# A change to a kernel

A Trainium2 kernel in raw Bass for eight cores. Each change is traced through the code before it is run; then its result is given, and at the end why.

## The inputs

From the reference program:

~~~python
kernel_name = 'mk_adaln_d1_jaxref_1024_bcaef6'
def setup_inputs(seed: int = 0):
    np.random.seed(seed)
    _w = jnp.asarray
    def _L0_attn_setup():
        import jax, jax.numpy as jnp
        import numpy as np
        B, S, H = (8, 1024, 1024)
        HEADS = 8
        HD = H // HEADS
        LAMBDA_INIT = 0.8
        LN_EPS = 1e-05
        key = jax.random.key(seed)
        ks = jax.random.split(key, 16)
        xavier = float(np.sqrt(6.0 / (H + H)))
        inp = {'hidden_states': jax.random.normal(ks[0], (B, S, H), dtype=jnp.float32), 'Wq': jax.random.uniform(ks[1], (H, H), jnp.float32, -xavier, xavier), 'bq': jnp.zeros((H,), jnp.float32), 'Wk': jax.random.uniform(ks[2], (H, H), jnp.float32, -xavier, xavier), 'bk': jnp.zeros((H,), jnp.float32), 'Wv': jax.random.uniform(ks[3], (H, H), jnp.float32, -xavier, xavier), 'bv': jnp.zeros((H,), jnp.float32), 'Wo': jax.random.uniform(ks[4], (H, H), jnp.float32, -xavier, xavier), 'bo': jnp.zeros((H,), jnp.float32), 'lambda_q1': 0.02 * jax.random.normal(ks[5], (HD,), jnp.float32), 'lambda_k1': 0.02 * jax.random.normal(ks[6], (HD,), jnp.float32), 'lambda_q2': 0.02 * jax.random.normal(ks[7], (HD,), jnp.float32), 'lambda_k2': 0.02 * jax.random.normal(ks[8], (HD,), jnp.float32), 'ln_w': jnp.ones((H,), jnp.float32), 'ln_b': jnp.zeros((H,), jnp.float32)}
        return inp
    _L0_attn_in = _L0_attn_setup()
    def _L0_ffn_setup():
        import jax, jax.numpy as jnp
        import numpy as np
        N_EMBD = 1024
        N_STATE = 4096
        key = jax.random.key(seed)
        k_x, k_w1, k_b1, k_w2, k_b2 = jax.random.split(key, 5)
        x = jax.random.normal(k_x, (4, 2048, N_EMBD), dtype=jnp.float32)
        w1 = jax.random.normal(k_w1, (N_EMBD, N_STATE), dtype=jnp.float32) * (1.0 / np.sqrt(N_EMBD))
        b1 = jax.random.normal(k_b1, (N_STATE,), dtype=jnp.float32) * 0.02
        w2 = jax.random.normal(k_w2, (N_STATE, N_EMBD), dtype=jnp.float32) * (1.0 / np.sqrt(N_STATE))
        b2 = jax.random.normal(k_b2, (N_EMBD,), dtype=jnp.float32) * 0.02
        return {'x': x, 'w1': w1, 'b1': b1, 'w2': w2, 'b2': b2}
    _L0_ffn_in = _L0_ffn_setup()
    _L0_c = _w((lambda *s: np.random.randn(*s).astype(np.float32) * 0.05)(8, 1024))
    _L0_wmod = _w((lambda *s: np.random.randn(*s).astype(np.float32) * 0.05)(1024, 6 * 1024) * (1024 ** -0.5))
    _d = {
        "L0_attn_hidden_states": _L0_attn_in["hidden_states"],
        "L0_attn_Wq": _L0_attn_in["Wq"],
        "L0_attn_bq": _L0_attn_in["bq"],
        "L0_attn_Wk": _L0_attn_in["Wk"],
        "L0_attn_bk": _L0_attn_in["bk"],
        "L0_attn_Wv": _L0_attn_in["Wv"],
        "L0_attn_bv": _L0_attn_in["bv"],
        "L0_attn_Wo": _L0_attn_in["Wo"],
        "L0_attn_bo": _L0_attn_in["bo"],
        "L0_attn_lambda_q1": _L0_attn_in["lambda_q1"],
        "L0_attn_lambda_k1": _L0_attn_in["lambda_k1"],
        "L0_attn_lambda_q2": _L0_attn_in["lambda_q2"],
        "L0_attn_lambda_k2": _L0_attn_in["lambda_k2"],
        "L0_attn_ln_w": _L0_attn_in["ln_w"],
        "L0_attn_ln_b": _L0_attn_in["ln_b"],
        "L0_ffn_w1": _L0_ffn_in["w1"],
        "L0_ffn_b1": _L0_ffn_in["b1"],
        "L0_ffn_w2": _L0_ffn_in["w2"],
        "L0_ffn_b2": _L0_ffn_in["b2"],
        "L0_c": _L0_c,
        "L0_wmod": _L0_wmod,
    }
    _x0 = _d["L0_attn_hidden_states"]
    _d["L0_attn_hidden_states"] = jax.random.normal(jax.random.fold_in(jax.random.key(seed), 1), (8, 4096, 1024), dtype=_x0.dtype)
    del _x0
    return _d
~~~

## The kernel

This version passes the check below. Parts that the changes do not touch are left out, as marked.

~~~python
import itertools
import numpy as np
from contextlib import ExitStack
import concourse.bass as bass
import concourse.mybir as mybir
from concourse.bass_utils import run_bass_kernel_spmd
F32 = mybir.dt.float32
BF16 = mybir.dt.bfloat16
AF = mybir.ActivationFunctionType
ALU = mybir.AluOpType
AXX = mybir.AxisListType.X
B, S, H, HEADS, HD, FF = 8, 4096, 1024, 8, 128, 4096
NT = S // 128
KT = H // 128
MT = FF // 128
CW = 512
NC = S // CW
QCW = 1024
NQC = S // QCW
NSEG = HEADS * NQC
NG = NSEG * NT
EPS = 1e-5
ISQ = float(1.0 / np.sqrt(HD))
LAMBDA_INIT = 0.8
OUT_SCALE = 1.0 - LAMBDA_INIT
NEG_HALF_LN_HD = float(-0.5 * np.log(HD))
R0 = 16512
RV = R0 + 65536
RW = RV + 33024
SL = [RW + 32768, RW + 49152, RW + 65536]
EX = SL[2] + 16384
AO = EX + 6144
SQ = AO + 4096
STG = SQ + 2048
CN = STG + 16384
C_C, C_BQ, C_BK, C_LNW, C_LNB, C_B1, C_L = 0, 8, 16, 24, 32, 40, 72
ORDER = [(h, qc) for h in range(6) for qc in range(NQC)]
ORDER += [(h, qc) for qc in range(NQC) for h in (6, 7)]
AVJ = [(0, 0), (0, 129), (0, 258), (1, 0), (1, 129), (1, 258), (2, 0), (2, 129)]
LAG = 3
class Waits:
    def __init__(self, engine):
        self.engine = engine
        self.passed = {}
    def wait_ge(self, sem, value):
        if self.passed.get(sem.name, 0) < value:
            self.engine.wait_ge(sem, value)
            self.passed[sem.name] = value
def use(atoms, after, before=()):
    return list(before), list(atoms), list(after)
def proj_use(h, c, w, after):
    return use([[("proj", h, c, w, kt)] for kt in range(KT)], [("proj_out", h, c, w)] + after)
def proj_uses(h, between):
    for c in range(NC):
        yield proj_use(h, c, 0, [] if c else [("square", h, c, 0)])
        if c:
            yield use([[("norm", h, c - 1)]], [("norm_out", h, c - 1), ("square", h, c, 0)])
        yield proj_use(h, c, 1, [("square", h, c, 1)])
        yield from between.get(c, ())
    yield use([[("norm", h, NC - 1)]], [("norm_out", h, NC - 1), ("bound_a", h)])
def bound_uses(h):
    yield use([[("bound_t", h)]], [("bound_t_out", h)])
    yield use([[("bound_b", h)]], [])
def mod2_use(j):
    load = [("mod2_load", j + 1)] if j < 7 else []
    atoms = [[("mod2", j, i, kt) for i in (i2, i2 + 1) for kt in range(KT)] for i2 in (0, 2)]
    return use(atoms, load + [("mod2_out", j)])
def head_uses(h):
    between = {1: [mod2_use(2 * h)], 5: [mod2_use(2 * h + 1)]} if h < 4 else {}
    if h >= 1:
        between[0] = bound_uses(h + 1)
    yield from proj_uses(h + 2, between)
def fold_uses():
    for ch in range(2):
        for i in range(2):
            yield use([[("wo_fold", ch, i, kt)] for kt in range(KT)],
                      [("wo_fold_out", ch, i, 0)] + [("later", ("wo_fold_out", ch, 1, n)) for n in range(1, KT)
                                             if i])
def tile_uses(t):
    def more(n, *steps):
        return list(steps) if t + n < NT else []
    def back(n, *steps):
        return list(steps) if t >= n else []
# ... lines 84 to 91 left out
FOLD_IT = 24 * NT + 14
TILE_IT = 26 * NT + 13
AT = {0: [("mod2_load", 0)], 24 * NT: [("wo_load",)],
# ... lines 95 to 103 left out
    def __init__(self, steps):
        self.steps, self.todo = steps, []
        self.atoms = self.after = None
        self.pause, self.credit, self.end = 0, 0.0, 0
    def give(self, uses, end):
        self.todo += uses
        self.end = end
    def left(self):
        return sum(len(a) for _, a, _ in self.todo) + len(self.atoms or ())
    def begin(self):
        before, self.atoms, self.after = self.todo.pop(0)
        self.atoms = list(self.atoms)
        self.steps.extend(before)
    def atom(self):
        self.steps.extend(self.atoms.pop(0))
        if not self.atoms:
            self.steps.extend(self.after)
            self.atoms = None
            self.pause = 2
# ... lines 123 to 141 left out
    def rest(self):
        while self.todo or self.atoms:
            if self.atoms is None:
                self.begin()
            self.atom()
        self.pause = 0
# ... lines 148 to 150 left out
    tiles = list(range(NT))
# ... lines 152 to 187 left out
        for _, atoms, after in tile_uses(t):
# ... lines 189 to 197 left out
USE_OF = {"proj": 4, "norm": 3, "bound_t": 2, "bound_b": 2, "mod2": 2, "wo_fold": 3, "wo": 3}
# ... lines 199 to 210 left out
        bank = next(cycle)
# ... lines 212 to 216 left out
def build_nc():
    nc = bass.Bass("TRN2", target_bir_lowering=False)
    def din(name, shape):
        return nc.dram_tensor(name, shape, F32, kind="ExternalInput").ap()
# ... lines 221 to 229 left out
    out_d = nc.dram_tensor("out", [S, H], F32, kind="ExternalOutput").ap()
    ao_scr = nc.dram_tensor("ao_scr", [S, H], BF16, kind="Internal").ap()
    x1_scr = nc.dram_tensor("x1_scr", [S, H], F32, kind="Internal").ap()
    g_scr = nc.dram_tensor("g_scr", [2, H], F32, kind="Internal").ap()
    h2_scr = nc.dram_tensor("h2_scr", [S, H], BF16, kind="Internal").ap()
    w2b = nc.dram_tensor("w2b", [FF, H], BF16, kind="Internal").ap()
    root = ExitStack()
    def at(name, n, dt, off, parts=128):
        return nc.alloc_sbuf_tensor_at(name, [parts, n], dt, offset=off)
# ... lines 239 to 259 left out
    sqA = [at("sqA%d" % i, CW, BF16, AO + 2048 + 1024 * i) for i in range(4)]
# ... lines 261 to 281 left out
    def const(name, n, dt):
        size = -(-n * (2 if dt == BF16 else 4) // 32) * 32
        t = at(name, n, dt, cn_off[0])
        cn_off[0] += size
        return t
    ident_b = const("ident_b", 128, BF16)
    p2m7 = const("p2m7", 128, F32)
# ... lines 289 to 297 left out
    nhl_c = const("nhl_c", 1, F32)
# ... lines 299 to 301 left out
    nk2 = [const("nk2_%d" % i, 2, BF16) for i in range(2)]
    bnd = [const("bnd%d" % i, 4, F32) for i in range(2)]
    bst = const("bst", 8 * 6, F32)
    mvA = [const("mvA%d" % i, 8, F32) for i in range(2)]
    rsA = [const("rsA%d" % i, 4, F32) for i in range(2)]
    nmA = [const("nmA%d" % i, 4, F32) for i in range(2)]
# ... lines 308 to 313 left out
    sc = [root.enter_context(nc.psum_tensor("sc%d" % i, [128, 1024], F32)) for i in range(2)]
    bk = [root.enter_context(nc.psum_tensor("bk%d" % i, [128, 512], F32)) for i in range(4)]
    def bank(i):
        if i < 4:
            return sc[i // 2][:, (i % 2) * 512:(i % 2 + 1) * 512]
        return bk[i - 4][:, :]
    def bank_bf(i):
        return bank(i).bitcast(BF16)
    def sem(name):
        return root.enter_context(nc.semaphore(name))
# ... lines 324 to 327 left out
    d_wv = [sem("d_wv%d" % i) for i in range(4)]
# ... lines 329 to 339 left out
    d_hf = [sem("d_hf%d" % i) for i in range(2)]
    d_xf = [sem("d_xf%d" % i) for i in range(4)]
    d_so = [sem("d_so%d" % i) for i in range(4)]
    s_const = sem("const")
    s_ident = sem("ident")
    p_start, v_start, a_start = sem("p_start"), sem("v_start"), sem("a_start")
    v_bn, v_mv, a_ln, a_rs, g_nm = (sem(n) for n in ("v_bn", "v_mv", "a_ln", "a_rs", "g_nm"))
    v_h, a_h = sem("v_h"), sem("a_h")
    p_T, v_hT, a_hT = sem("p_T"), sem("v_hT"), sem("a_hT")
    p_qk1, a_qk1, g_sq1, p_nm1 = (sem(n) for n in ("p_qk1", "a_qk1", "g_sq1", "p_nm1"))
    v_nk, p_bt = sem("v_nk"), sem("p_bt")
    v_wvc, p_v, v_v, g_ones = sem("v_wvc"), sem("p_v"), sem("v_v"), sem("g_ones")
    v_b0, v_b1, a_b2, p_b3, a_b4, v_b5 = (sem("bnd%d" % i) for i in range(6))
    p_sc, a_exp, p_av01, p_av, v_rec, v_av = (
        sem(n) for n in ("p_sc", "a_exp", "p_av01", "p_av", "v_rec", "v_av"))
    p_use, v_use, a_use = sem("p_use"), sem("v_use"), sem("a_use")
    v_sq, v_tg, v_gate, v_lnr, v_gab, v_ga = (
        sem(n) for n in ("v_sq", "v_tg", "v_gate", "v_lnr", "v_gab", "v_ga"))
# ... lines 358 to 362 left out
        sem(n) for n in ("v_hm", "g_gbb", "g_xb", "p_u", "a_u", "p_y", "v_y", "v_f"))
# ... lines 364 to 366 left out
    def done_pe(key):
        return uses[key][0] + 1
    def emptied(key):
        return use_sem[uses[key][2]], uses[key][3]
    last_proj = ("proj", 7, NC - 1, 1)
    def wait_x1(e, t):
        e.wait_ge(*emptied(("wo", t, 1)))
    def wait_hT(e, c, kt):
        if kt < 2:
            e.wait_ge(v_hT, c + 1)
        else:
            e.wait_ge(a_hT, 3 * c + kt // 2)
    def wait_h(e, t):
        c, i = t // 4, t % 4
        if i < 2:
            e.wait_ge(v_h, 2 * c + i + 1)
        else:
            e.wait_ge(a_h, 2 * c + i - 1)
    def wait_kq(e, h, what, c):
        if h < 2:
            e.wait_ge(a_qk1, 4 * c + 2 * h + what + 1)
        else:
            s, n = emptied(("proj", h, c, what))
            e.wait_ge(s, n)
    def wait_use(e, key):
        e.wait_ge(p_use, done_pe(key))
    def wait_bank(e, key):
        before = uses[key][4]
        b = uses[key][1]
        if before is not None:
            s, n = emptied(before)
            e.wait_ge(s, n)
        elif b == 7:
            e.wait_ge(a_b4, 2)
        else:
            e.wait_ge(a_exp, NG)
    wvv = wv_st[:, :].rearrange("p (k n) -> p k n", k=KT)
    Wvd = Wv_d[:, :].rearrange("(k p) n -> p k n", p=128)
    wm1v = wm1[:, :].rearrange("p (k n) -> p k n", k=KT)
    Wkqd = [d[:, :].rearrange("(k p) n -> p k n", p=128) for d in (Wk_d, Wq_d)]
    def seg_of(g):
        return ORDER[g // NT]
    def av_out(m, b):
        n = 3 if b < 2 else 2
        return n, bk[b][:, 0:129 * n].rearrange("p (j c) -> p j c", c=129)
    def tensor_program(tensor):
        pe = Waits(tensor)
        def mm(out, lhsT, rhs, start, stop):
            return tensor.matmul(out, lhsT, rhs, start=start, stop=stop, skip_group_check=True)
        pe.wait_ge(d_vec, 160)
        pe.wait_ge(s_ident, 1)
        mm(bank(7)[:, 0:76], rows[:, :], ident_f[0:76, 0:76], True, True).then_inc(p_start, 1)
        pe.wait_ge(v_start, 2)
        pe.wait_ge(s_const, 2)
        mm(bank(7)[:, 80:82], p2m7[:, :], lam4[:, 0:2], True, True).then_inc(p_start, 1)
        def transposes(c):
            pe.wait_ge(v_h, 2 * c + 2)
            pe.wait_ge(a_h, 2 * c + 2)
            for kp in range(4):
                b = kp
                if c and kp == 0:
                    pe.wait_ge(v_hT, c)
                elif c:
                    pe.wait_ge(a_hT, 3 * (c - 1) + kp)
                if b in (2, 3) and c > LAG + 1:
                    pe.wait_ge(v_v, 4 * (c - LAG - 1))
                for k2 in range(2):
                    kt = 2 * kp + k2
                    for i in range(4):
                        ins = tensor.transpose(
                            bank_bf(b)[:, k2 * 512 + i * 128:k2 * 512 + (i + 1) * 128],
                            h_bf[i][:, kt * 128:(kt + 1) * 128], ident_b[:, :])
                ins.then_inc(p_T, 1)
        def norms(c):
            for h in range(2):
                for w in range(2):
                    n = 4 * c + 2 * h + w
                    pe.wait_ge(g_sq1, n + 1)
                    if c == 0:
                        pe.wait_ge(v_start, 6)
                    for i in range(4):
                        col = NT * w + 4 * c + i
                        ins = mm(bank(6 + h)[:, col:col + 1], sqA[2 * h + w][:, i * 128:(i + 1) * 128],
                                 ones64[:, 0:1], True, True)
                    ins.then_inc(p_nm1, 1)
        def bound_t(h, b):
            return mm(bank(b)[0:2, 128:256], nk2[h % 2][:, 0:2], ident_b[:, :], True, True)
        def bound_b(h, b):
            return mm(bank(b)[:, 256:257], p2m7[0:2, :], bnd[h % 2][0:2, 2:3], True, True)
        def qk_first(c, h):
            for w in range(2):
                n = 4 * c + 2 * h + w
                b = 4 + w
                if n >= 2:
                    pe.wait_ge(a_qk1, n - 1)
                pe.wait_ge(d_wa, 32)
                for kt in range(KT):
                    wait_hT(pe, c, kt)
                    i = mm(bank(b), W01[w][:, kt * 256 + h * 128:kt * 256 + (h + 1) * 128],
                           hT[:, kt * S + c * CW:kt * S + (c + 1) * CW], kt == 0, kt == KT - 1)
                i.then_inc(p_qk1, 1)
        def v_proj(c):
            pe.wait_ge(v_wvc, KT)
            for i in range(4):
                t = 4 * c + i
                b = 2 + i % 2
                ct = min(c + LAG + 1, NC - 1)
                pe.wait_ge(a_hT, 3 * ct + b)
                if t >= 2:
                    pe.wait_ge(v_v, t - 1)
                for kt in range(KT):
                    ins = mm(bank(b), hT[:, kt * S + t * 128:kt * S + (t + 1) * 128],
                             Wvc[:, kt * CW:(kt + 1) * CW], kt == 0, kt == KT - 1)
                ins.then_inc(p_v, 1)
        pe.wait_ge(a_start, 1)
        transposes(0)
        for j in range(16):
            pe.wait_ge(d_wm[j // 4], 16)
            for kt in range(KT):
                i = mm(bank(6)[:, j:j + 1], wm1[:, kt * 2048 + j * 128:kt * 2048 + (j + 1) * 128],
                       silu_T[:, kt:kt + 1], kt == 0, kt == KT - 1)
        i.then_inc(p_start, 1)
        for c in range(NC):
            qk_first(c, 0)
            if c >= 1:
                norms(c - 1)
            if c + 1 < NC:
                transposes(c + 1)
            qk_first(c, 1)
            if c >= LAG:
                v_proj(c - LAG)
        norms(NC - 1)
        v_proj(NC - LAG)
        for h in range(2):
            pe.wait_ge(v_nk, h + 1)
            bound_t(h, 6 + h).then_inc(p_bt, 1)
        v_proj(NC - LAG + 1)
        for h in range(2):
            pe.wait_ge(a_b2, h + 1)
            bound_b(h, 6 + h).then_inc(p_b3, 1)
        for c in range(NC - LAG + 2, NC):
            v_proj(c)
        def av_bank(g, b):
            h, qc = seg_of(g)
            kt = g % NT
            for j in range(3 * b, min(3 * b + 3, 8)):
                off = AVJ[j][1]
                i = mm(bk[b][:, off:off + 129], expT[g % 4][:, j * 128:(j + 1) * 128],
                       v_aug[:, kt * 516 + (h % 4) * 129:kt * 516 + (h % 4 + 1) * 129],
                       kt == 0 and off == 0, kt == NT - 1)
            if b == 2:
                i.then_inc(p_av, 1)
            elif kt == NT - 1:
                i.then_inc(p_av01, 1)
# ... lines 521 to 550 left out
        for step in steps:
# ... lines 552 to 590 left out
            elif kind == "proj":
# ... lines 592 to 597 left out
                if kt == KT - 1:
                    i.then_inc(p_use, 1)
            elif kind == "norm":
                _, h, c = step
                wait_bank(pe, step)
                for w in range(2):
                    pe.wait_ge(v_sq, 2 * NC * (h - 2) + 2 * c + w + 1)
                    for i in range(4):
                        ins = mm(bank(7)[:, 4 * w + i:4 * w + i + 1],
                                 sqF[w][:, i * 128:(i + 1) * 128], ones64[:, 0:1], True, True)
                ins.then_inc(p_use, 1)
            elif kind == "bound_t":
                h = step[1]
                wait_bank(pe, step)
                pe.wait_ge(v_nk, h + 1)
                bound_t(h, 7).then_inc(p_use, 1)
            elif kind == "bound_b":
                h = step[1]
                wait_bank(pe, step)
                pe.wait_ge(a_b2, h + 1)
                bound_b(h, 7).then_inc(p_use, 1)
            elif kind == "mod2":
                _, j, i, kt = step
                if kt == 0 and i == 0:
                    wait_bank(pe, step[:2])
                    pe.wait_ge(d_wms, 16 * (j + 1))
                ins = mm(bank(7)[:, i:i + 1], wms[:, kt * 512 + i * 128:kt * 512 + (i + 1) * 128],
                         silu_T[:, kt:kt + 1], kt == 0, kt == KT - 1)
                if (i, kt) == (3, KT - 1):
                    ins.then_inc(p_use, 1)
            elif kind == "wo_fold":
                _, ch, i, kt = step
# ... lines 630 to 636 left out
                if kt == KT - 1:
                    ins.then_inc(p_use, 1)
            elif kind == "wo":
                _, t, ch, kt = step
# ... lines 641 to 659 left out
    def scalar_program(scalar):
        sa = Waits(scalar)
        def act(out, in_, fn, bias=0.0, scale=1.0):
            return scalar.activation(out, in_, fn, bias=bias, scale=scale)
        scalar.dma_start(bvbc[:, :], bv_d[:].partition_broadcast(128)).then_inc(d_bv, 16)
        sa.wait_ge(v_start, 1)
        act(silu_T[:, :], vecT[:, C_C:C_C + 8], AF.Silu).then_inc(a_start, 1)
        sa.wait_ge(p_start, 2)
        act(lam4[:, 2:4], bank(7)[:, 80:82], AF.Exp, scale=128.0).then_inc(a_start, 1)
        def rstd(c):
            mvv = mvA[c % 2][:, :].rearrange("p (i s) -> p i s", s=2)
            sa.wait_ge(v_mv, 4 * c + 4)
            sa.wait_ge(s_const, 2)
            act(rsA[c % 2][:, :], mvv[:, :, 1], AF.Ln, bias=eps_c[:, 0:1]).then_inc(a_ln, 1)
            sa.wait_ge(a_ln, c + 1)
            act(rsA[c % 2][:, :], rsA[c % 2][:, :], AF.Exp, scale=-0.5).then_inc(a_rs, 1)
        def norm(c):
            sa.wait_ge(g_nm, 2 * c + 2)
            if c:
                sa.wait_ge(p_T, 4 * c)
            for i in (2, 3):
                act(h_bf[i][:, :], xr[(4 * c + i) % 8][:, :], AF.Identity,
                    bias=nmA[c % 2][:, i:i + 1], scale=rsA[c % 2][:, i:i + 1]).then_inc(a_h, 1)
        def hT_out(c):
            for kp in range(1, 4):
                b = kp
                sa.wait_ge(p_T, 4 * c + kp + 1)
                sa.wait_ge(v_start, 6)
                for k2 in range(2):
                    kt = 2 * kp + k2
                    i = act(hT[:, kt * S + c * CW:kt * S + (c + 1) * CW],
                            bank_bf(b)[:, k2 * 512:(k2 + 1) * 512], AF.Identity,
                            bias=saT[:, kt:kt + 1], scale=caT[:, kt:kt + 1])
                i.then_inc(a_hT, 1)
        def qk_out(c, h):
            for w, (dst, col) in enumerate(((kS[h], C_BK), (qS[h], C_BQ))):
                sa.wait_ge(p_qk1, 4 * c + 2 * h + w + 1)
                act(dst[:, c * CW:(c + 1) * CW], bank(4 + w), AF.Identity,
                    bias=vecT[:, col + h:col + h + 1]).then_inc(a_qk1, 1)
        rstd(0)
        norm(0)
        hT_out(0)
        rstd(1)
        norm(1)
        for c in range(NC):
            qk_out(c, 0)
            if c + 1 < NC:
                hT_out(c + 1)
            qk_out(c, 1)
            if c + 2 < NC:
                rstd(c + 2)
                norm(c + 2)
        def bound_ln(h):
            sa.wait_ge(v_b1, h + 1)
            act(bnd[h % 2][0:2, 2:3], bnd[h % 2][0:2, 1:2], AF.Ln).then_inc(a_b2, 1)
        def bound_exp(h, b):
            return act(bnd[h % 2][:, 3:4], bank(b)[:, 256:257], AF.Exp, bias=nhl_c[:, 0:1], scale=64.0)
        for h in range(2):
            bound_ln(h)
        for h in range(2):
            sa.wait_ge(p_b3, h + 1)
            bound_exp(h, 6 + h).then_inc(a_b4, 1)
        def gelu(b, mt):
            n = MT * b + mt
            sa.wait_ge(p_u, n + 1)
            act(g_sb[mt][:, :], bank(n % 3), AF.Gelu,
                bias=vecT[:, C_B1 + mt:C_B1 + mt + 1]).then_inc(a_u, 1)
        for step in steps:
            kind = step[0]
            if kind == "qk":
                g = step[1]
                h, qc = seg_of(g)
                sa.wait_ge(p_sc, g + 1)
                sa.wait_ge(v_b5, h + 1)
                if g >= 4:
                    sa.wait_ge(p_av, g - 3)
                act(expT[g % 4][:, :], sc[g % 2][:, :], AF.Exp, bias=Bneg[:, h:h + 1],
                    scale=ISQ).then_inc(a_exp, 1)
            elif kind == "bound_t_out":
                bound_ln(step[1])
            elif kind == "bound_b":
                wait_use(sa, step)
                bound_exp(step[1], 7).then_inc(a_use, 1)
            elif kind == "up":
                gelu(step[1], step[2])
        for b in range(1, NC):
            for mt in range(MT):
                gelu(b, mt)
    def vector_program(vector):
        ve = Waits(vector)
        def tt(out, a, b, op):
            return vector.tensor_tensor(out, a, b, op)
        def ts(out, a, s1, s2, op0, op1=None):
            if op1 is None:
                return vector.tensor_scalar(out, a, s1, None, op0)
            return vector.tensor_scalar(out, a, s1, s2, op0, op1)
        def stt(out, a, s, b, op0, op1):
            return vector.scalar_tensor_tensor(out, a, s, b, op0, op1)
        ve.wait_ge(s_const, 1)
        ts(ident_f[:, :], iota_t[:, :], 0.0, None, ALU.is_equal)
        ts(ident_b[:, :], iota_t[:, :], 0.0, None, ALU.is_equal).then_inc(s_ident, 1)
        ve.wait_ge(p_start, 1)
        vector.tensor_copy(vecT[:, :], bank(7)[:, 0:76]).then_inc(v_start, 1)
        lv = vecT[:, C_L:C_L + 4].rearrange("p (a b) -> p a b", b=2)
        ve.wait_ge(v_start, 1)
        tt(lam4[:, 0:2], lv[:, :, 0], lv[:, :, 1], ALU.mult).then_inc(v_start, 1)
        ve.wait_ge(a_start, 2)
        tt(lam4[:, 4:5], lam4[:, 2:3], lam4[:, 3:4], ALU.subtract).then_inc(v_start, 1)
        ve.wait_ge(v_start, 3)
        ts(lamneg[:, :], lam4[:, 4:5], LAMBDA_INIT, -1.0, ALU.add, ALU.mult).then_inc(v_start, 1)
        ve.wait_ge(v_start, 4)
        ve.wait_ge(d_bv, 16)
        stt(bveff[:, :], bvbc[:, CW:H], lamneg[:, 0:1], bvbc[:, 0:CW], ALU.mult,
            ALU.add).then_inc(v_start, 1)
        def stats(c, tiles):
            for i in tiles:
                t = 4 * c + i
                x = xr[t % 8]
                ve.wait_ge(d_x[t % 8], 16 * (t // 8 + 1))
                vector.bn_stats(bst[:, 12 * i:12 * i + 6], x[:, 0:512])
                vector.bn_stats(bst[:, 12 * i + 6:12 * i + 12], x[:, 512:1024]).then_inc(v_bn, 1)
                ve.wait_ge(v_bn, t + 1)
                vector.bn_aggr(mvA[c % 2][:, 2 * i:2 * i + 2],
                               bst[:, 12 * i:12 * i + 12]).then_inc(v_mv, 1)
        def norm(c):
            ve.wait_ge(a_rs, c + 1)
            if c:
                ve.wait_ge(p_T, 4 * c)
            for i in range(2):
                ts(h_bf[i][:, :], xr[(4 * c + i) % 8][:, :], mvA[c % 2][:, 2 * i:2 * i + 1],
                   rsA[c % 2][:, i:i + 1], ALU.subtract, ALU.mult).then_inc(v_h, 1)
        def hT_out(c):
            ve.wait_ge(p_T, 4 * c + 1)
            ve.wait_ge(v_start, 6)
            for kt in range(2):
                i = ts(hT[:, kt * S + c * CW:kt * S + (c + 1) * CW],
                       bank_bf(0)[:, kt * 512:(kt + 1) * 512], caT[:, kt:kt + 1],
                       saT[:, kt:kt + 1], ALU.mult, ALU.add)
            i.then_inc(v_hT, 1)
        def wv_combine(q):
            ve.wait_ge(d_wv[q], 16)
            ve.wait_ge(v_start, 4)
            for kt in (2 * q, 2 * q + 1):
                stt(Wvc[:, kt * CW:(kt + 1) * CW], wvv[:, kt, CW:H], lamneg[:, 0:1],
                    wvv[:, kt, 0:CW], ALU.mult, ALU.add).then_inc(v_wvc, 1)
        def v_out(c, tiles=range(4)):
            ve.wait_ge(v_start, 5)
            for i in tiles:
                t = 4 * c + i
                ve.wait_ge(p_v, t + 1)
                tt(v_aug[:, t * 516:(t + 1) * 516].rearrange("p (j c) -> p j c", j=4)[:, :, 0:128],
                   bank(2 + i % 2).rearrange("p (j c) -> p j c", j=4),
                   bveff[:, :].rearrange("p (j c) -> p j c", j=4), ALU.add).then_inc(v_v, 1)
        def part_max(h, norms):
            vector.reduce_max(nk2[h % 2][:, 0:2], norms.rearrange("p (w n) -> p w n", w=2),
                              axis=AXX).then_inc(v_nk, 1)
        def bound_max(h, b):
            return vector.reduce_max(bnd[h % 2][0:2, 0:1], bank(b)[0:2, 128:256], axis=AXX)
        def bound_clamp(h):
            r = h % 2
            ts(bnd[r][0:2, 1:2], bnd[r][0:2, 0:1], 1e-30, None, ALU.max).then_inc(v_b1, 1)
        stats(0, range(4))
        norm(0)
        ve.wait_ge(p_start, 3)
        vector.tensor_copy(saT[:, :], bank(6)[:, 0:8])
        ts(caT[:, :], bank(6)[:, 8:16], 1.0, None, ALU.add).then_inc(v_start, 1)
        hT_out(0)
        stats(1, range(4))
        norm(1)
        for c in range(NC):
            if c + 2 < NC:
                stats(c + 2, range(2))
            if c + 1 < NC:
                hT_out(c + 1)
            if c + 2 < NC:
                stats(c + 2, range(2, 4))
            if c == LAG:
                wv_combine(2)
                wv_combine(3)
            if c >= LAG:
                v_out(c - LAG, range(2))
            if c + 2 < NC:
                norm(c + 2)
            if c >= LAG:
                v_out(c - LAG, range(2, 4))
            if c == LAG - 1:
                wv_combine(0)
                wv_combine(1)
        ve.wait_ge(p_nm1, 4 * NC)
        for h in range(2):
            part_max(h, bank(6 + h)[:, 0:2 * NT])
        v_out(NC - LAG)
        for h in range(2):
            ve.wait_ge(p_bt, h + 1)
            bound_max(h, 6 + h).then_inc(v_b0, 1)
            ve.wait_ge(v_b0, h + 1)
            bound_clamp(h)
        v_out(NC - LAG + 1)
        for h in range(2):
            ve.wait_ge(a_b4, h + 1)
            ts(Bneg[:, h:h + 1], bnd[h][:, 3:4], -1.0, None, ALU.mult).then_inc(v_b5, 1)
        for c in range(NC - LAG + 2, NC):
            v_out(c)
        def row_stats(o, src, mv, s_bn, s_mv, n):
            vector.bn_stats(bst[:, o:o + 6], src[:, 0:512])
            vector.bn_stats(bst[:, o + 6:o + 12], src[:, 512:1024]).then_inc(s_bn, 1)
            ve.wait_ge(s_bn, n)
            vector.bn_aggr(mv[:, :], bst[:, o:o + 12]).then_inc(s_mv, 1)
        def modulate(b):
            ve.wait_ge(d_hf[b % 2], 16 * (b // 2 + 1))
            for kt in range(KT):
                v = h2F[b % 2][:, kt * CW:(kt + 1) * CW]
                i = ts(v, v, cbT[:, kt:kt + 1], sbT[:, kt:kt + 1], ALU.mult, ALU.add)
            i.then_inc(v_hm, 1)
        n_gab = 0
        for step in steps:
# ... lines 876 to 901 left out
            elif kind == "square":
# ... lines 903 to 906 left out
                if (h, c) != (2, 0):
                    wait_use(ve, ("norm", h, c - 1) if c else ("norm", h - 1, NC - 1))
                tt(sqF[w][:, :], dst[:, cs], dst[:, cs], ALU.mult).then_inc(v_sq, 1)
            elif kind == "norm_out":
                _, h, c = step
                wait_use(ve, ("norm", h, c))
                vector.tensor_copy(
                    nall[h % 2][:, :].rearrange("p (w n) -> p w n", w=2)[:, :, 4 * c:4 * c + 4],
                    bank(7)[:, 0:8].rearrange("p (w i) -> p w i", w=2)).then_inc(v_use, 1)
            elif kind == "bound_a":
                h = step[1]
                ve.wait_ge(*emptied(("norm", h, NC - 1)))
                part_max(h, nall[h % 2][:, :])
            elif kind == "bound_t_out":
                h = step[1]
                wait_use(ve, ("bound_t", h))
                bound_max(h, 7).then_inc(v_use, 1)
                ve.wait_ge(*emptied(("bound_t", h)))
                bound_clamp(h)
            elif kind == "bound_b":
                h = step[1]
                ve.wait_ge(*emptied(step))
                ts(Bneg[:, h:h + 1], bnd[h % 2][:, 3:4], -1.0, None, ALU.mult).then_inc(v_b5, 1)
            elif kind == "mod2_out":
                j = step[1]
                wait_use(ve, ("mod2", j))
                if j < 2:
                    vector.tensor_copy(sbT[:, 4 * j:4 * j + 4], bank(7)[:, 0:4]).then_inc(v_use, 1)
                elif j < 4:
                    ts(cbT[:, 4 * j - 8:4 * j - 4], bank(7)[:, 0:4], 1.0, None,
                       ALU.add).then_inc(v_use, 1)
                else:
                    if j > 4:
                        ve.wait_ge(d_g[(j - 1) % 2], 16 * ((j - 1) // 2 - 1))
                    ts(tg[0][:, :], bank(7)[:, 0:4], 0.0, 2.0, ALU.is_ge, ALU.mult)
                    vector.tensor_copy(tg[1][:, :], bank(7)[:, 0:4]).then_inc(v_use, 1)
                    ve.wait_ge(*emptied(("mod2", j)))
                    stt(tg[1][:, :], tg[1][:, :], -1.0, tg[1][:, :], ALU.mult,
# ... lines 945 to 1011 left out
        for t in range(NT):
            if t % 4 == 0 and 4 <= t < NT - 4:
                modulate(t // 4 + 1)
            for ch in range(2):
                n = 2 * t + ch
                cs = slice(ch * 512, (ch + 1) * 512)
                ve.wait_ge(p_y, n + 1)
                tt(yt[ch][:, :], bank(3 + n % 4), gb_b[:, cs], ALU.mult).then_inc(v_y, 1)
                ve.wait_ge(v_y, n + 1)
                ve.wait_ge(g_xb, t + 1)
                tt(x1f[t % 4][:, cs], x1f[t % 4][:, cs], yt[ch][:, :], ALU.add).then_inc(v_f, 1)
    def gpsimd_program(gpsimd):
        po = Waits(gpsimd)
        gpsimd.iota(iota_t[:, :], pattern=[[-1, 128]], base=0, channel_multiplier=1,
                    allow_small_or_imprecise_dtypes=True).then_inc(s_const, 1)
        gpsimd.memset(p2m7[:, :], 2.0 ** -7)
        gpsimd.memset(ones64[:, :], 1.0)
        gpsimd.memset(eps_c[:, :], EPS)
        gpsimd.memset(nh_c[:, :], -0.5)
        gpsimd.memset(nhl_c[:, :], NEG_HALF_LN_HD).then_inc(s_const, 1)
        for j in range(4):
            if j == 3:
                for i in range(2):
                    gpsimd.dma_start(W01[i][:, :].rearrange("p (k n) -> p k n", k=KT),
                                     Wkqd[i][:, :, 0:256]).then_inc(d_wa, 16)
            gpsimd.dma_start(wm1v[:, :, j * 512:(j + 1) * 512],
                             wmod_d[:, j * 512:(j + 1) * 512].rearrange("(k p) n -> p k n", p=128)
                             ).then_inc(d_wm[j], 16)
        def rstd(c):
            mvv = mvA[c % 2][:, :].rearrange("p (i s) -> p i s", s=2)
            po.wait_ge(a_rs, c + 1)
            gpsimd.tensor_tensor(nmA[c % 2][:, :], mvv[:, :, 0], rsA[c % 2][:, :],
                                 ALU.mult).then_inc(g_nm, 1)
            po.wait_ge(g_nm, 2 * c + 1)
            gpsimd.tensor_scalar(nmA[c % 2][:, :], nmA[c % 2][:, :], -1.0, None,
                                 ALU.mult).then_inc(g_nm, 1)
        def squares(c, h):
            for w, dst in enumerate((kS[h], qS[h])):
                n = 4 * c + 2 * h + w
                src = dst[:, c * CW:(c + 1) * CW]
                po.wait_ge(a_qk1, n + 1)
                if c:
                    po.wait_ge(p_nm1, n - 3)
                gpsimd.tensor_tensor(sqA[2 * h + w][:, :], src, src, ALU.mult).then_inc(g_sq1, 1)
        rstd(0)
        rstd(1)
        for c in range(NC):
            squares(c, 0)
            squares(c, 1)
            if c + 2 < NC:
                rstd(c + 2)
        po.wait_ge(v_wvc, KT)
        gpsimd.memset(v_aug[:, :].rearrange("p (t c) -> p t c", c=129)[:, :, 128:129],
                      1.0).then_inc(g_ones, 1)
        po.wait_ge(v_h, 2 * NC)
        po.wait_ge(a_h, 2 * NC)
        for i in range(2):
            gpsimd.dma_start(Wre[i][:, :].rearrange("p (k n) -> p k n", k=KT),
                             Wkqd[i][:, :, 256:H]).then_inc(d_wb, 16)
        n_rt = 0
        for step in steps:
            kind = step[0]
            if kind == "mod2_load":
                j = step[1]
                col = (3 * H, 4 * H, 2 * H, 5 * H)[j // 2] + (j % 2) * 512
                if j:
                    wait_use(po, ("mod2", j - 1))
                else:
                    po.wait_ge(p_T, 4 * NC)
                gpsimd.dma_start(wms[:, :].rearrange("p (k n) -> p k n", k=KT),
                                 wmod_d[:, col:col + 512].rearrange("(k p) n -> p k n", p=128)
# ... lines 1083 to 1136 left out
        for t in range(NT):
            po.wait_ge(d_xf[t % 4], 16 * (t // 4 + 1))
            gpsimd.tensor_tensor(x1f[t % 4][:, :], x1f[t % 4][:, :], gbb2[:, :],
                                 ALU.add).then_inc(g_xb, 1)
    def sync_program(sync):
        sp = Waits(sync)
        for off, n, d in ((C_C, 8, c_d), (C_BQ, 8, bq_d), (C_BK, 8, bk_d), (C_LNW, 8, lnw_d),
                          (C_LNB, 8, lnb_d), (C_B1, 32, b1_d)):
            sync.dma_start(rows[off:off + n, :], d[:].rearrange("(k p) -> k p", p=128)).then_inc(d_vec, 16)
        for i, d in enumerate((lq1_d, lk1_d, lq2_d, lk2_d)):
            sync.dma_start(rows[C_L + i:C_L + i + 1, :], d[None, :]).then_inc(d_vec, 16)
        def x_first(c):
            for i in range(4):
                t = 4 * c + i
                if t >= 8:
                    wait_h(sp, t - 8)
                if c:
                    sp.wait_ge(d_wm[3], 16)
                sync.dma_start(xr[t % 8][:, :], x_d[t * 128:(t + 1) * 128, :]).then_inc(d_x[t % 8], 16)
        x_first(0)
        x_first(1)
        for c in range(2, NC):
            x_first(c)
            if c in (4, 5):
                for q in (2 * c - 8, 2 * c - 7):
                    sync.dma_start(wvv[:, 2 * q:2 * q + 2, :],
                                   Wvd[:, 2 * q:2 * q + 2, :]).then_inc(d_wv[q], 16)
        def h2_load(b):
            for t in range(4 * b, 4 * b + 4):
                sp.wait_ge(d_h2[t % 3], 16 * (t // 3 + 1))
            if b >= 2:
                sp.wait_ge(p_u, MT * (b - 1))
            elif b == 1:
                sp.wait_ge(p_av, NG)
                for m in (NSEG - 2, NSEG - 1):
                    sp.wait_ge(d_ao[m % 2], 16 * (m // 2 + 1))
            else:
                sp.wait_ge(p_sc, 24 * NT)
            sync.dma_start_transpose(h2F[b % 2][:, :].rearrange("p (k n) -> p k n", k=KT),
                                     h2_scr[b * CW:(b + 1) * CW, :]).then_inc(d_hf[b % 2], 16)
        for step in steps:
# ... lines 1178 to 1255 left out
        def x1_load(t):
            if t >= 4:
                sp.wait_ge(d_so[t % 4], 16 * (t // 4))
            sync.dma_start(x1f[t % 4][:, :], x1_scr[t * 128:(t + 1) * 128, :]).then_inc(d_xf[t % 4], 16)
# ... lines 1260 to 1282 left out
_NC_CACHE = None
def kernel(**inputs):
    global _NC_CACHE
    if _NC_CACHE is None:
        _NC_CACHE = build_nc()
# ... lines 1288 to 1325 left out
~~~

## The check

Each version is built for the chip and then run in the instruction-level simulator with its race detector on. The run must end, and the outputs must be finite and agree with the reference within bounds. A version can fail by a data race, a semaphore race, a deadlock, NaN or inf, wrong values, a read of memory that it has not written, or a refusal by the build. The simulator fills memory that was never written with NaN and refuses most reads of bytes that still belong to an earlier tile.

## Change 1, to the kernel above

~~~diff
--- before.py
+++ after.py
@@ -37,7 +37,8 @@
 ORDER = [(h, qc) for h in range(6) for qc in range(NQC)]
 ORDER += [(h, qc) for qc in range(NQC) for h in (6, 7)]
 AVJ = [(0, 0), (0, 129), (0, 258), (1, 0), (1, 129), (1, 258), (2, 0), (2, 129)]
-LAG = 3
+TB = (0, 1, 2, 0)
+VB = (3, 6)
 class Waits:
     def __init__(self, engine):
         self.engine = engine
@@ -343,7 +344,7 @@
     s_const = sem("const")
     s_ident = sem("ident")
     p_start, v_start, a_start = sem("p_start"), sem("v_start"), sem("a_start")
-    v_bn, v_mv, a_ln, a_rs, g_nm = (sem(n) for n in ("v_bn", "v_mv", "a_ln", "a_rs", "g_nm"))
+    v_bn, v_mv, a_ln, a_rs, v_nm = (sem(n) for n in ("v_bn", "v_mv", "a_ln", "a_rs", "v_nm"))
     v_h, a_h = sem("v_h"), sem("a_h")
     p_T, v_hT, a_hT = sem("p_T"), sem("v_hT"), sem("a_hT")
     p_qk1, a_qk1, g_sq1, p_nm1 = (sem(n) for n in ("p_qk1", "a_qk1", "g_sq1", "p_nm1"))
@@ -423,13 +424,11 @@
             pe.wait_ge(v_h, 2 * c + 2)
             pe.wait_ge(a_h, 2 * c + 2)
             for kp in range(4):
-                b = kp
+                b = TB[kp]
                 if c and kp == 0:
-                    pe.wait_ge(v_hT, c)
-                elif c:
-                    pe.wait_ge(a_hT, 3 * (c - 1) + kp)
-                if b in (2, 3) and c > LAG + 1:
-                    pe.wait_ge(v_v, 4 * (c - LAG - 1))
+                    pe.wait_ge(a_hT, 3 * c)
+                elif kp == 3:
+                    pe.wait_ge(v_hT, c + 1)
                 for k2 in range(2):
                     kt = 2 * kp + k2
                     for i in range(4):
@@ -445,14 +444,14 @@
                     if c == 0:
                         pe.wait_ge(v_start, 6)
                     for i in range(4):
-                        col = NT * w + 4 * c + i
-                        ins = mm(bank(6 + h)[:, col:col + 1], sqA[2 * h + w][:, i * 128:(i + 1) * 128],
+                        col = 2 * NT * h + NT * w + 4 * c + i
+                        ins = mm(bank(7)[:, col:col + 1], sqA[2 * h + w][:, i * 128:(i + 1) * 128],
                                  ones64[:, 0:1], True, True)
                     ins.then_inc(p_nm1, 1)
-        def bound_t(h, b):
-            return mm(bank(b)[0:2, 128:256], nk2[h % 2][:, 0:2], ident_b[:, :], True, True)
-        def bound_b(h, b):
-            return mm(bank(b)[:, 256:257], p2m7[0:2, :], bnd[h % 2][0:2, 2:3], True, True)
+        def bound_t(h, off=128):
+            return mm(bank(7)[0:2, off:off + 128], nk2[h % 2][:, 0:2], ident_b[:, :], True, True)
+        def bound_b(h, off=128):
+            return mm(bank(7)[:, off + 128:off + 129], p2m7[0:2, :], bnd[h % 2][0:2, 2:3], True, True)
         def qk_first(c, h):
             for w in range(2):
                 n = 4 * c + 2 * h + w
@@ -465,15 +464,15 @@
                     i = mm(bank(b), W01[w][:, kt * 256 + h * 128:kt * 256 + (h + 1) * 128],
                            hT[:, kt * S + c * CW:kt * S + (c + 1) * CW], kt == 0, kt == KT - 1)
                 i.then_inc(p_qk1, 1)
-        def v_proj(c):
+        def v_proj(c, tiles=range(4)):
             pe.wait_ge(v_wvc, KT)
-            for i in range(4):
+            for i in tiles:
                 t = 4 * c + i
-                b = 2 + i % 2
-                ct = min(c + LAG + 1, NC - 1)
-                pe.wait_ge(a_hT, 3 * ct + b)
+                b = VB[i % 2]
                 if t >= 2:
                     pe.wait_ge(v_v, t - 1)
+                else:
+                    pe.wait_ge(v_start, 6)
                 for kt in range(KT):
                     ins = mm(bank(b), hT[:, kt * S + t * 128:kt * S + (t + 1) * 128],
                              Wvc[:, kt * CW:(kt + 1) * CW], kt == 0, kt == KT - 1)
@@ -488,24 +487,33 @@
         i.then_inc(p_start, 1)
         for c in range(NC):
             qk_first(c, 0)
-            if c >= 1:
-                norms(c - 1)
-            if c + 1 < NC:
+            qk_first(c, 1)
+            if c == 0:
+                transposes(1)
+                continue
+            norms(c - 1)
+            if c == 1:
+                v_proj(0)
+            if c < NC - 2:
+                v_proj(c, (0, 1))
                 transposes(c + 1)
-            qk_first(c, 1)
-            if c >= LAG:
-                v_proj(c - LAG)
+                v_proj(c, (2, 3))
+            elif c == NC - 2:
+                v_proj(c, (0,))
+                transposes(c + 1)
+                v_proj(c, (1,))
+        v_proj(NC - 2, (2, 3))
+        v_proj(NC - 1, (0,))
         norms(NC - 1)
-        v_proj(NC - LAG)
+        v_proj(NC - 1, (1,))
         for h in range(2):
             pe.wait_ge(v_nk, h + 1)
-            bound_t(h, 6 + h).then_inc(p_bt, 1)
-        v_proj(NC - LAG + 1)
+            bound_t(h, 128 + 129 * h).then_inc(p_bt, 1)
+        v_proj(NC - 1, (2,))
         for h in range(2):
             pe.wait_ge(a_b2, h + 1)
-            bound_b(h, 6 + h).then_inc(p_b3, 1)
-        for c in range(NC - LAG + 2, NC):
-            v_proj(c)
+            bound_b(h, 128 + 129 * h).then_inc(p_b3, 1)
+        v_proj(NC - 1, (3,))
         def av_bank(g, b):
             h, qc = seg_of(g)
             kt = g % NT
@@ -610,12 +618,12 @@
                 h = step[1]
                 wait_bank(pe, step)
                 pe.wait_ge(v_nk, h + 1)
-                bound_t(h, 7).then_inc(p_use, 1)
+                bound_t(h).then_inc(p_use, 1)
             elif kind == "bound_b":
                 h = step[1]
                 wait_bank(pe, step)
                 pe.wait_ge(a_b2, h + 1)
-                bound_b(h, 7).then_inc(p_use, 1)
+                bound_b(h).then_inc(p_use, 1)
             elif kind == "mod2":
                 _, j, i, kt = step
                 if kt == 0 and i == 0:
@@ -674,7 +682,7 @@
             sa.wait_ge(a_ln, c + 1)
             act(rsA[c % 2][:, :], rsA[c % 2][:, :], AF.Exp, scale=-0.5).then_inc(a_rs, 1)
         def norm(c):
-            sa.wait_ge(g_nm, 2 * c + 2)
+            sa.wait_ge(v_nm, c + 1)
             if c:
                 sa.wait_ge(p_T, 4 * c)
             for i in (2, 3):
@@ -682,7 +690,7 @@
                     bias=nmA[c % 2][:, i:i + 1], scale=rsA[c % 2][:, i:i + 1]).then_inc(a_h, 1)
         def hT_out(c):
             for kp in range(1, 4):
-                b = kp
+                b = TB[kp]
                 sa.wait_ge(p_T, 4 * c + kp + 1)
                 sa.wait_ge(v_start, 6)
                 for k2 in range(2):
@@ -696,29 +704,23 @@
                 sa.wait_ge(p_qk1, 4 * c + 2 * h + w + 1)
                 act(dst[:, c * CW:(c + 1) * CW], bank(4 + w), AF.Identity,
                     bias=vecT[:, col + h:col + h + 1]).then_inc(a_qk1, 1)
-        rstd(0)
-        norm(0)
-        hT_out(0)
-        rstd(1)
-        norm(1)
         for c in range(NC):
+            rstd(c)
+            norm(c)
+            hT_out(c)
             qk_out(c, 0)
-            if c + 1 < NC:
-                hT_out(c + 1)
             qk_out(c, 1)
-            if c + 2 < NC:
-                rstd(c + 2)
-                norm(c + 2)
         def bound_ln(h):
             sa.wait_ge(v_b1, h + 1)
             act(bnd[h % 2][0:2, 2:3], bnd[h % 2][0:2, 1:2], AF.Ln).then_inc(a_b2, 1)
-        def bound_exp(h, b):
-            return act(bnd[h % 2][:, 3:4], bank(b)[:, 256:257], AF.Exp, bias=nhl_c[:, 0:1], scale=64.0)
+        def bound_exp(h, off=128):
+            return act(bnd[h % 2][:, 3:4], bank(7)[:, off + 128:off + 129], AF.Exp, bias=nhl_c[:, 0:1],
+                       scale=64.0)
         for h in range(2):
             bound_ln(h)
         for h in range(2):
             sa.wait_ge(p_b3, h + 1)
-            bound_exp(h, 6 + h).then_inc(a_b4, 1)
+            bound_exp(h, 128 + 129 * h).then_inc(a_b4, 1)
         def gelu(b, mt):
             n = MT * b + mt
             sa.wait_ge(p_u, n + 1)
@@ -739,7 +741,7 @@
                 bound_ln(step[1])
             elif kind == "bound_b":
                 wait_use(sa, step)
-                bound_exp(step[1], 7).then_inc(a_use, 1)
+                bound_exp(step[1]).then_inc(a_use, 1)
             elif kind == "up":
                 gelu(step[1], step[2])
         for b in range(1, NC):
@@ -781,8 +783,13 @@
                 ve.wait_ge(v_bn, t + 1)
                 vector.bn_aggr(mvA[c % 2][:, 2 * i:2 * i + 2],
                                bst[:, 12 * i:12 * i + 12]).then_inc(v_mv, 1)
+        def shift(c):
+            mvv = mvA[c % 2][:, :].rearrange("p (i s) -> p i s", s=2)
+            ve.wait_ge(a_rs, c + 1)
+            stt(nmA[c % 2][:, :], mvv[:, :, 0], -1.0, rsA[c % 2][:, :], ALU.mult,
+                ALU.mult).then_inc(v_nm, 1)
         def norm(c):
-            ve.wait_ge(a_rs, c + 1)
+            shift(c)
             if c:
                 ve.wait_ge(p_T, 4 * c)
             for i in range(2):
@@ -808,13 +815,13 @@
                 t = 4 * c + i
                 ve.wait_ge(p_v, t + 1)
                 tt(v_aug[:, t * 516:(t + 1) * 516].rearrange("p (j c) -> p j c", j=4)[:, :, 0:128],
-                   bank(2 + i % 2).rearrange("p (j c) -> p j c", j=4),
+                   bank(VB[i % 2]).rearrange("p (j c) -> p j c", j=4),
                    bveff[:, :].rearrange("p (j c) -> p j c", j=4), ALU.add).then_inc(v_v, 1)
         def part_max(h, norms):
             vector.reduce_max(nk2[h % 2][:, 0:2], norms.rearrange("p (w n) -> p w n", w=2),
                               axis=AXX).then_inc(v_nk, 1)
-        def bound_max(h, b):
-            return vector.reduce_max(bnd[h % 2][0:2, 0:1], bank(b)[0:2, 128:256], axis=AXX)
+        def bound_max(h, off=128):
+            return vector.reduce_max(bnd[h % 2][0:2, 0:1], bank(7)[0:2, off:off + 128], axis=AXX)
         def bound_clamp(h):
             r = h % 2
             ts(bnd[r][0:2, 1:2], bnd[r][0:2, 0:1], 1e-30, None, ALU.max).then_inc(v_b1, 1)
@@ -826,40 +833,42 @@
         hT_out(0)
         stats(1, range(4))
         norm(1)
-        for c in range(NC):
-            if c + 2 < NC:
-                stats(c + 2, range(2))
-            if c + 1 < NC:
-                hT_out(c + 1)
-            if c + 2 < NC:
-                stats(c + 2, range(2, 4))
-            if c == LAG:
-                wv_combine(2)
-                wv_combine(3)
-            if c >= LAG:
-                v_out(c - LAG, range(2))
-            if c + 2 < NC:
-                norm(c + 2)
-            if c >= LAG:
-                v_out(c - LAG, range(2, 4))
-            if c == LAG - 1:
-                wv_combine(0)
-                wv_combine(1)
+        hT_out(1)
+        for q in range(4):
+            wv_combine(q)
+        for i in range(4):
+            v_out(0, (i,))
+            stats(2, (i,))
+        norm(2)
+        v_out(1, (0, 1))
+        hT_out(2)
+        v_out(1, (2, 3))
+        for c in range(2, NC - 2):
+            stats(c + 1, range(4))
+            norm(c + 1)
+            v_out(c, (0, 1))
+            hT_out(c + 1)
+            v_out(c, (2, 3))
+        stats(NC - 1, range(4))
+        norm(NC - 1)
+        v_out(NC - 2, (0,))
+        hT_out(NC - 1)
+        v_out(NC - 2, (1, 2, 3))
+        v_out(NC - 1, (0,))
         ve.wait_ge(p_nm1, 4 * NC)
         for h in range(2):
-            part_max(h, bank(6 + h)[:, 0:2 * NT])
-        v_out(NC - LAG)
+            part_max(h, bank(7)[:, 2 * NT * h:2 * NT * (h + 1)])
+        v_out(NC - 1, (1,))
         for h in range(2):
             ve.wait_ge(p_bt, h + 1)
-            bound_max(h, 6 + h).then_inc(v_b0, 1)
+            bound_max(h, 128 + 129 * h).then_inc(v_b0, 1)
             ve.wait_ge(v_b0, h + 1)
             bound_clamp(h)
-        v_out(NC - LAG + 1)
+        v_out(NC - 1, (2,))
         for h in range(2):
             ve.wait_ge(a_b4, h + 1)
             ts(Bneg[:, h:h + 1], bnd[h][:, 3:4], -1.0, None, ALU.mult).then_inc(v_b5, 1)
-        for c in range(NC - LAG + 2, NC):
-            v_out(c)
+        v_out(NC - 1, (3,))
         def row_stats(o, src, mv, s_bn, s_mv, n):
             vector.bn_stats(bst[:, o:o + 6], src[:, 0:512])
             vector.bn_stats(bst[:, o + 6:o + 12], src[:, 512:1024]).then_inc(s_bn, 1)
@@ -920,7 +929,7 @@
             elif kind == "bound_t_out":
                 h = step[1]
                 wait_use(ve, ("bound_t", h))
-                bound_max(h, 7).then_inc(v_use, 1)
+                bound_max(h).then_inc(v_use, 1)
                 ve.wait_ge(*emptied(("bound_t", h)))
                 bound_clamp(h)
             elif kind == "bound_b":
@@ -1037,14 +1046,6 @@
             gpsimd.dma_start(wm1v[:, :, j * 512:(j + 1) * 512],
                              wmod_d[:, j * 512:(j + 1) * 512].rearrange("(k p) n -> p k n", p=128)
                              ).then_inc(d_wm[j], 16)
-        def rstd(c):
-            mvv = mvA[c % 2][:, :].rearrange("p (i s) -> p i s", s=2)
-            po.wait_ge(a_rs, c + 1)
-            gpsimd.tensor_tensor(nmA[c % 2][:, :], mvv[:, :, 0], rsA[c % 2][:, :],
-                                 ALU.mult).then_inc(g_nm, 1)
-            po.wait_ge(g_nm, 2 * c + 1)
-            gpsimd.tensor_scalar(nmA[c % 2][:, :], nmA[c % 2][:, :], -1.0, None,
-                                 ALU.mult).then_inc(g_nm, 1)
         def squares(c, h):
             for w, dst in enumerate((kS[h], qS[h])):
                 n = 4 * c + 2 * h + w
@@ -1053,13 +1054,9 @@
                 if c:
                     po.wait_ge(p_nm1, n - 3)
                 gpsimd.tensor_tensor(sqA[2 * h + w][:, :], src, src, ALU.mult).then_inc(g_sq1, 1)
-        rstd(0)
-        rstd(1)
         for c in range(NC):
             squares(c, 0)
             squares(c, 1)
-            if c + 2 < NC:
-                rstd(c + 2)
         po.wait_ge(v_wvc, KT)
         gpsimd.memset(v_aug[:, :].rearrange("p (t c) -> p t c", c=129)[:, :, 128:129],
                       1.0).then_inc(g_ones, 1)
@@ -1155,12 +1152,10 @@
                 sync.dma_start(xr[t % 8][:, :], x_d[t * 128:(t + 1) * 128, :]).then_inc(d_x[t % 8], 16)
         x_first(0)
         x_first(1)
+        for q in range(4):
+            sync.dma_start(wvv[:, 2 * q:2 * q + 2, :], Wvd[:, 2 * q:2 * q + 2, :]).then_inc(d_wv[q], 16)
         for c in range(2, NC):
             x_first(c)
-            if c in (4, 5):
-                for q in (2 * c - 8, 2 * c - 7):
-                    sync.dma_start(wvv[:, 2 * q:2 * q + 2, :],
-                                   Wvd[:, 2 * q:2 * q + 2, :]).then_inc(d_wv[q], 16)
         def h2_load(b):
             for t in range(4 * b, 4 * b + 4):
                 sp.wait_ge(d_h2[t % 3], 16 * (t // 3 + 1))
~~~

### Trace

1. The diff, in order.
 - `LAG` goes; `TB = (0, 1, 2, 0)` and `VB = (3, 6)` name the PSUM banks for transposes and V projections.
 - Semaphore `g_nm` becomes `v_nm`.
 - `transposes`: bank `TB[kp]`, with waits on `a_hT >= 3c` (kp 0, c > 0) and `v_hT >= c + 1` (kp 3).
 - `norms`: all columns in bank 7 at `64h + 32w + 4c + i`; `bound_t`/`bound_b` take an offset in bank 7.
 - `v_proj`: banks 3 and 6, a tile list, `v_start >= 6` for the first two tiles.
 - The tensor main loop and tail are reordered; the bound steps lose their bank argument.
 - Scalar: `norm` waits on `v_nm`, `hT_out` uses `TB`, and the chunk order is rstd, norm, hT_out, qk_out, qk_out.
 - Vector: new `shift` writes `nmA`; `v_out` and the bound reads follow the new banks; the main loop is reordered.
 - GpSimd loses `rstd`; sync loads `wvv` right after `x_first(1)`.

2. Names. No printed line of the new version reads `LAG` or `g_nm`. `v_nm` is incremented once per `shift(c)`, and ScalarE waits for `c + 1`. The old count of two per chunk came from two GpSimd instructions, so the new number is consistent.

3. `shift(c)` as an operation. `stt(nmA, mean, -1.0, rsA, mult, mult)` gives minus mean times rstd, the value that the two removed GpSimd operations gave. Both tensor inputs and the output are 128-partition SBUF tensors starting at partition 0, legal for VectorE. The means come from the vector queue's `bn_aggr`, and `ve.wait_ge(a_rs, c + 1)` follows ScalarE's wait on `v_mv >= 4c + 4`, so they are complete. `rsA` is covered by `a_rs`.

4. Transposes, reuse of bank 0. In one chunk, kp 0 and kp 3 both write bank 0: `h` columns 0 to 255 first, then 768 to 1023. Must VectorE have emptied bank 0 before kp 3 overwrites it? Yes: its `hT_out(c)` reads `bank_bf(0)` for kt 0 and 1 and increments `v_hT` once. The guard is `elif kp == 3: pe.wait_ge(v_hT, c + 1)`. For kp 0 of the next chunk, `a_hT >= 3c` means ScalarE has finished all three copies of chunk c - 1, including kp 3 from bank 0. Banks 1 and 2 are covered by the same count. The hazards are guarded; it remains to be seen whether each guard can be met.

5. Can the kp 3 guard be met at c = 0? The first branch is `if c and kp == 0`, false for c = 0. At kp = 3 the second branch is taken and asks for `v_hT >= 1`. The tensor queue order, in lines that the diff leaves as they are, is:
 - `pe.wait_ge(a_start, 1)`
 - `transposes(0)`
 - `for j in range(16):` modulation matmuls into bank 6
 - `i.then_inc(p_start, 1)`

 `p_start` reaches 1 at the transpose of `rows`, 2 at the lambda matmul, and 3 only at this last line, after `transposes(0)`.

6. Who raises `v_hT`? The only increment is VectorE's `i.then_inc(v_hT, 1)` in `hT_out`. Its queue runs `stats(0, range(4))`, `norm(0)`, `ve.wait_ge(p_start, 3)`, the writes of `saT` and `caT` (the sixth `v_start` increment), then `hT_out(0)`. Inside, `hT_out` also needs `v_start >= 6`. So `v_hT = 1` needs `p_start = 3`.

7. Could TensorE reach the modulation matmuls while the kp 3 wait is pending? They sit later on the same queue. The Trainium skill's TensorE page allows only LDWEIGHTS to be pulled ahead; MATMULs start and complete in program order. The wait is an instruction of the same stream, ahead of those matmuls. `Waits.wait_ge` emits it because nothing has passed `v_hT` before. The cycle is closed: TensorE waits for `v_hT >= 1`, VectorE waits for `p_start >= 3`, and the increment lies behind TensorE's wait.

8. Could any other engine break it? ScalarE at this time has done `rstd(0)`, `norm(0)` and is in `hT_out(0)`: `p_T >= 2` is met since kp 0 to 2 give `p_T = 3`, then it waits `v_start >= 6`, which is behind the same VectorE wait. GpSimd's `squares(0, 0)` waits `a_qk1 >= 1`, which needs the q/k projections. Sync issues loads only; no DMA increments `v_hT` or `p_start`. Nothing breaks the cycle.

9. Is everything before the stall reachable, so that this is the first failure? The vec transpose needs `d_vec >= 160`: ten DMAs of 16. `v_start` reaches 5 through `d_bv`, lamneg and bveff, and `a_start` reaches 2 from the two activations. ScalarE's `norm(0)` needs `v_nm >= 1`, from VectorE's `shift(0)`, which needs `a_rs >= 1`, from ScalarE's own `rstd(0)`; no loop there. VectorE then writes two `h_bf` tiles and ScalarE the other two, so `transposes(0)` starts with `v_h = 2`, `a_h = 2`. It issues kp 0, 1, 2 into distinct banks 0, 1, 2, none of which has an earlier user. No unordered pair appears up to that point.

10. The old order for comparison: bank `kp` was distinct for each kp, and at c = 0 no branch asked for `v_hT` or `a_hT`. `transposes(0)` could finish before modulation; sharing bank 0 is what adds the dependency.

11. The remaining places, briefly. `norms` columns run from 0 to 127, `bound_t` for h = 0 takes 128 to 255 and `bound_b` column 256; for h = 1, 257 to 384 and 385. All fit 512 with no overlap in bytes. But `bound_t(0)` waits only `v_nk >= 1`, while VectorE's `part_max(1)` may still be reading bank 7, and the PSUM page says that two engines on one bank and quadrant collide at any address. `bound_b(1)` against ScalarE's `bound_exp(0)` has the same shape. These are possible bank conflicts near the end of the first phase, far later than the stall.

12. `v_proj` banks: bank 6 holds modulation columns until `v_start >= 6`, which tiles 0 and 1 wait for, and later tiles wait `v_v >= t - 1`, two tiles back, which is the same bank. Closed. `wvv` loads move earlier; what else uses its bytes lies in omitted lines.

13. Weighing. The bank 7 overlaps are late. The cycle between `v_hT >= 1` in `transposes(0)` and `p_start >= 3` in VectorE occurs on every schedule, at the first chunk, before any output is written. The forecast is a deadlock.

Verdict before the run: it deadlocks (chance of passing: 2 in 100).

### Result

The version deadlocked.

~~~text
DeadlockException: Deadlock detected!
simulate(): machine quiescent with 5 timeline(s) still parked — deadlock:
  Core 0: DVE waits for PE, PE waits for DVE.
  Core 0: DVE is stuck at I-24619 (EventSemaphore, just before kernel.py:831): p_start (Sem167) is 2 and must be >= 3. PE I-1605 (Matmult, kernel.py:416) would add 1, but comes 140 instructions after I-1465, where PE is stuck.
  Core 0: PE is stuck at I-1465 (EventSemaphore, just before kernel.py:435): v_hT (Sem178) is 0 and must be >= 1. DVE I-24625 (TensorScalarPtr, kernel.py:757) would add 1, but comes 6 instructions after I-24619, where DVE is stuck; 7 more instructions would add to it.
  Core 0: SP is stuck at I-235 (EventSemaphore, just before kernel.py:1152): v_h (Sem175) is 2 and must be >= 3. DVE I-24649 (TensorScalarPtr, kernel.py:757) would add 1, but comes 30 instructions after I-24619, where DVE is stuck; 13 more instructions would add to it.
  Core 0: PL is stuck at I-853 (EventSemaphore, just before kernel.py:1056): a_qk1 (Sem181) is 0 and must be >= 1. ACT I-20784 (Activation, kernel.py:671) would add 1, but comes 10 instructions after I-20774, where ACT is stuck; 31 more instructions would add to it.
  Core 0: ACT is stuck at I-20774 (EventSemaphore, just before kernel.py:671): v_start (Sem168) is 5 and must be >= 6. DVE I-24621 (TensorScalarPtr, kernel.py:756) would add 1, but comes 2 instructions after I-24619, where DVE is stuck.
~~~

## Trying a fix

Steps 5 to 7 found this fault: PE's I-1465 is the kp 3 guard `v_hT >= 1` in `transposes(0)`, and DVE's I-24619 waits for `p_start` 3, stuck at 2. I-1605 ends the modulation loop, which must come before that guard.

~~~diff
--- before.py
+++ after.py
@@ -479,5 +479,4 @@
                 ins.then_inc(p_v, 1)
         pe.wait_ge(a_start, 1)
-        transposes(0)
         for j in range(16):
             pe.wait_ge(d_wm[j // 4], 16)
@@ -486,4 +485,5 @@
                        silu_T[:, kt:kt + 1], kt == 0, kt == KT - 1)
         i.then_inc(p_start, 1)
+        transposes(0)
         for c in range(NC):
             qk_first(c, 0)
~~~

The modulation matmuls need only `silu_T` and the `d_wm` loads, so `p_start` reaches 3 before any transpose. VectorE can then raise `v_start` to 6 and, after kp 0, `v_hT` to 1, which meets the bank 0 guard. The later queue orders close on paper. Left are the earlier `wvv` loads, whose placement is not printed, the hand-over of bank 6, and the shared bank 7 of step 11, so a hidden race is possible. Chance of passing: 72 in 100.

The patched version failed with a data race.

~~~text
PsumBankConflict: PSUM bank conflict (core 0): PE WRITE(bk3) and the earlier DVE READ(bk3) both use PSUM bank 7, partitions 0-31, and nothing orders them: the earlier instruction is DVE instruction #184 and engine PE is only synchronized with DVE instructions through #183. Two engines may not access one 2048-byte PSUM bank within the same 32-partition quadrant at the same time, reads included and whether or not their bytes overlap (here partitions 0-127 on DVE and 0-1 on PE): the bank is one single-ported RAM per partition and the hardware does not arbitrate. On trn2 the NEFF runs to completion and NRT reports TRAINIUM_NC_ERROR_TYPE_PSUM_COLLISION (NRT_EXEC_COMPLETED_WITH_ERR, code 1004), a colliding read can return corrupted data and a colliding Activation or DVE write is mostly dropped; measured for every pairing of a PE write, an Activation read or write and a DVE read or write in one block, clean across quadrants and across banks. Order the two with a semaphore wait, or put them on different banks. (neuron-cc's scheduler fences such pairs, in a pass concourse does not run; Tile s
~~~

### A second try, on top of the first

The first deadlock is gone; the bank conflict suspected in step 11 now shows. PE's write to partitions 0-1 of bank 7 is `bound_t(0)`, behind `v_nk >= 1` only, so `part_max(1)`, DVE's #184, may still read the bank. The change moved both heads from banks 6 and 7 into 7. Three more pairs have the slip: `bound_t(1)` against `bound_max(0)`, `bound_b(0)` against `bound_max(1)`, and `bound_b(1)` against `bound_exp(0)`. Each engine must wait for both heads of the stage before, since disjoint columns do not help. `VB` also moved the odd V tiles to bank 6, which `av_bank` reuses as `bk[2]`. Left-out waits likely cover that through bank 3, yet no printed line does; a `v_v >= NT` wait at g 0 makes it certain.

~~~diff
--- before.py
+++ after.py
@@ -508,9 +508,9 @@
         v_proj(NC - 1, (1,))
         for h in range(2):
-            pe.wait_ge(v_nk, h + 1)
+            pe.wait_ge(v_nk, 2)
             bound_t(h, 128 + 129 * h).then_inc(p_bt, 1)
         v_proj(NC - 1, (2,))
         for h in range(2):
-            pe.wait_ge(a_b2, h + 1)
+            pe.wait_ge(a_b2, 2)
             bound_b(h, 128 + 129 * h).then_inc(p_b3, 1)
         v_proj(NC - 1, (3,))
@@ -518,4 +518,6 @@
             h, qc = seg_of(g)
             kt = g % NT
+            if g == 0:
+                pe.wait_ge(v_v, NT)
             for j in range(3 * b, min(3 * b + 3, 8)):
                 off = AVJ[j][1]
@@ -720,5 +722,5 @@
             bound_ln(h)
         for h in range(2):
-            sa.wait_ge(p_b3, h + 1)
+            sa.wait_ge(p_b3, 2)
             bound_exp(h, 128 + 129 * h).then_inc(a_b4, 1)
         def gelu(b, mt):
@@ -861,5 +863,5 @@
         v_out(NC - 1, (1,))
         for h in range(2):
-            ve.wait_ge(p_bt, h + 1)
+            ve.wait_ge(p_bt, 2)
             bound_max(h, 128 + 129 * h).then_inc(v_b0, 1)
             ve.wait_ge(v_b0, h + 1)
~~~

Each stage issues head 0 and head 1 back to back and nothing between them needs the next stage, so waiting for count 2 adds no cycle. Every hand-over of bank 7 between engines is then ordered, and `a_b4 >= 2` still guards its later users. `v_v` reaches 32 from V tiles already issued on the same tensor queue, so the new wait ends too. What remains is a conflict in lines that are not printed, above all at the start of the steps. Chance of passing: 85 in 100.

The patched version passed the check.

The pass bears out the new queue order and the bank 7 waits, though no run tested each bank 7 hunk alone, and the patched version was not run on a chip. Both faults are cured. `transposes(0)` no longer overlaps the `d_wm` loads, and the heads' bound stages in bank 7 no longer overlap. The `v_v` wait is a guess at left-out lines, perhaps only extra order.

## Why change 1 failed

A wait holds every later instruction of its own queue; that comes from code and message. The TensorE page lets only LDWEIGHTS be pulled ahead and keeps MATMULs in program order, so a chip would hang too (not run). Four distinct banks protected `transposes(0)` before the change.

The second rule is the PSUM page's: two engines may not be in one bank and quadrant at once, whatever their columns. Separate banks per head had protected the bound steps.

The trace in hindsight. The forecast was right, and by the true cause. Steps 5 to 7 decided it: the guard at c = 0, the sole source of `v_hT`, and the third `p_start` increment behind the guard.

Step 11's suspicion was also right: once the deadlock was gone, the checker reported its first pair. The step named two pairs and left out two of the same shape, `bound_t(1)` against `bound_max(0)` and `bound_b(0)` against `bound_max(1)`. The patched version orders all four; only the first was seen in a message. Step 12 left the earlier `wvv` load resting on omitted lines; the patched version keeps that load where the change put it, and passes.

To carry over. When a change makes two steps of one pass share a PSUM bank, run the new reuse wait by hand for the first chunk and check that the consumer's own start does not need an increment queued behind that wait. Where two heads come to share a bank, check each stage of one against the neighbouring stage of the other, even if their columns are disjoint.
